# A change to a kernel

A Trainium2 kernel in Tile for eight cores. Each change is traced through the code before it is run; then its result is given, and at the end why.

## The inputs

From the reference program:

~~~python
kernel_name = 'mk_flamingo_gated_d1_seqx_r4_cf25af'
~~~

The reference program's inputs, by name, type and shape, before any split over the cores:

~~~text
x: bfloat16 [16, 512, 256]
ctx_512: bfloat16 [16, 1601, 128]
g_xattn: bfloat16 [1]
g_ffn: bfloat16 [1]
L0_xattn_Wk: bfloat16 [256, 256]
L0_xattn_bk: bfloat16 [256]
L0_xattn_Wq: bfloat16 [256, 256]
L0_xattn_bq: bfloat16 [256]
L0_xattn_Wv: bfloat16 [256, 256]
L0_xattn_bv: bfloat16 [256]
L0_xattn_Wck: bfloat16 [128, 256]
L0_xattn_bck: bfloat16 [256]
L0_xattn_Wcq: bfloat16 [256, 256]
L0_xattn_bcq: bfloat16 [256]
L0_xattn_Wcv: bfloat16 [128, 256]
L0_xattn_bcv: bfloat16 [256]
L0_xattn_Wp: bfloat16 [256, 256]
L0_xattn_bp: bfloat16 [256]
L0_ffn_Wg: bfloat16 [256, 32]
L0_ffn_W1: bfloat16 [32, 256, 128]
L0_ffn_W2: bfloat16 [32, 128, 256]
L0_ffn_W3: bfloat16 [32, 256, 128]
L0_ffn_Ws1: bfloat16 [256, 256]
L0_ffn_Ws2: bfloat16 [256, 256]
L0_ffn_Ws3: bfloat16 [256, 256]
~~~

## The kernel

This version passes the check below.

~~~python
import concourse.bass as bass
import concourse.tile as tile
from concourse import mybir
from concourse.masks import make_identity
from concourse.kernels.custom_comms.mesh import tile_mesh_alltoall_device
F32 = mybir.dt.float32
BF = mybir.dt.bfloat16
I32 = mybir.dt.int32
AF = mybir.ActivationFunctionType
OP = mybir.AluOpType
AX = mybir.AxisListType
PSUM = bass.MemoryType.PSUM
DRAM = bass.MemoryType.DRAM
T, D, NKC, CC, H, E, HID = 512, 256, 1601, 128, 16, 32, 128
NKT = 13
REM = NKC - 12 * 128
BLOCKS = [(0, 0, 256), (0, 256, 256), (1, 0, 256), (1, 256, 128), (1, 384, 128)]
GROUPS = [list(range(8))]
def input_shard_spec():
    return {}
def kernel(tc, ins, outs):
    nc = tc.nc
    V, S, G, PE = nc.vector, nc.scalar, nc.gpsimd, nc.tensor
    out = outs[0]
    pid = nc.partition_id()
    with (
        tc.tile_pool(name="const", bufs=1) as cp,
        tc.tile_pool(name="work", bufs=2) as wk,
        tc.tile_pool(name="probs", bufs=6) as pp,
        tc.tile_pool(name="dram", bufs=2, space=DRAM) as dp,
        tc.tile_pool(name="psS", bufs=2, space=PSUM) as psS,
        tc.tile_pool(name="psA", bufs=1, space=PSUM) as psA,
        tc.tile_pool(name="psY", bufs=1, space=PSUM) as psY,
        tc.tile_pool(name="psM", bufs=2, space=PSUM) as psM,
    ):
        def misc(dt=F32):
            return psM.tile([128, 512] if dt == F32 else [128, 1024], dt, name="m", tag="m")
        xt, cx = [], []
        for b in range(2):
            t = cp.tile([128, 4, D], BF, name=f"x{b}")
            xt.append(t)
            c = cp.tile([128, NKT, CC], BF, name=f"ctx{b}")
            V.memset(c[:, 12, :], 0.0)
            cx.append(c)
        def load_batch(b):
            src = ins["x"][bass.ds(pid * 2 + b, 1)].rearrange("o (t p) d -> p (o t) d", p=128)
            nc.sync.dma_start(out=xt[b][:], in_=src)
            cs = ins["ctx_512"][bass.ds(pid * 2 + b, 1)]
            nc.sync.dma_start(out=cx[b][:, 0:12, :], in_=cs[:, 0:1536, :].rearrange("o (t p) d -> p (o t) d", p=128))
            nc.sync.dma_start(out=cx[b][0:REM, 12, :], in_=cs[:, 1536:NKC, :].rearrange("o p d -> p (o d)"))
        wraw = {}
        def load_w(nm, q):
            w = ins["L0_xattn_" + nm]
            t = cp.tile([128, w.shape[0] // 128, D], BF, name=nm + "r")
            q.dma_start(out=t[:], in_=w.rearrange("(p c) f -> p c f", p=128))
            wraw[nm] = t
        for nm in ("Wq", "Wk", "Wv"):
            load_w(nm, S)
        load_batch(0)
        for nm in ("Wcq", "Wck", "Wcv"):
            load_w(nm, S)
        brow = cp.tile([6, D], BF, name="brow")
        for i, nm in enumerate(("bq", "bk", "bcq", "bck", "bv", "bcv")):
            S.dma_start(out=brow[i : i + 1, :], in_=ins["L0_xattn_" + nm].rearrange("(o f) -> o f", o=1))
        wp = cp.tile([128, 4, D], BF, name="wp")
        V.memset(wp[:], 0.0)
        for j in range(4):
            for s_ in range(2):
                nc.sync.dma_start(
                    out=wp[32 * j : 32 * j + 16, s_::2, :],
                    in_=ins["L0_xattn_Wp"].rearrange("(g j s d) f -> j s d g f", g=2, j=4, s=2, d=16)[j, s_],
                )
        bph = cp.tile([1, D], BF, name="bph")
        nc.sync.dma_start(out=bph[:], in_=ins["L0_xattn_bp"].rearrange("(o f) -> o f", o=1))
        V.tensor_scalar(bph[:], bph[:], 0.5, None, op0=OP.mult)
        nc.sync.dma_start(out=wp[16:17, 0, :], in_=bph[:])
        gx = cp.tile([128, 2], BF, name="gx")
        nc.sync.dma_start(out=gx[:, 0:1], in_=ins["g_xattn"].rearrange("(o f) -> o f", o=1).broadcast_to([128, 1]))
        nc.sync.dma_start(out=gx[:, 1:2], in_=ins["g_ffn"].rearrange("(o f) -> o f", o=1).broadcast_to([128, 1]))
        wg = cp.tile([128, 2, E], BF, name="wg")
        nc.sync.dma_start(out=wg[:], in_=ins["L0_ffn_Wg"].rearrange("(p c) e -> p c e", p=128))
        load_batch(1)
        w1 = cp.tile([128, E + 2, 2, HID], BF, name="w1")
        w3 = cp.tile([128, E + 2, 2, HID], BF, name="w3")
        w2 = cp.tile([128, E + 2, D], BF, name="w2")
        for s in range(2):
            nc.sync.dma_start(out=w1[:, E + s], in_=ins["L0_ffn_Ws1"][:, s * 128 : s * 128 + 128].rearrange("(p c) h -> p c h", p=128))
            nc.sync.dma_start(out=w3[:, E + s], in_=ins["L0_ffn_Ws3"][:, s * 128 : s * 128 + 128].rearrange("(p c) h -> p c h", p=128))
            nc.sync.dma_start(out=w2[:, E + s], in_=ins["L0_ffn_Ws2"][s * 128 : s * 128 + 128, :])
        for e0 in range(0, E, 8):
            nc.sync.dma_start(out=w1[:, e0 : e0 + 8].rearrange("p e c h -> p e (c h)"), in_=ins["L0_ffn_W1"][e0 : e0 + 8].rearrange("e (p c) h -> p e (c h)", p=128))
            nc.sync.dma_start(out=w3[:, e0 : e0 + 8].rearrange("p e c h -> p e (c h)"), in_=ins["L0_ffn_W3"][e0 : e0 + 8].rearrange("e (p c) h -> p e (c h)", p=128))
            nc.sync.dma_start(out=w2[:, e0 : e0 + 8], in_=ins["L0_ffn_W2"][e0 : e0 + 8].rearrange("e h d -> h e d"))
        ident = cp.tile([128, 128], BF, name="ident")
        make_identity(nc, ident[:])
        tri = cp.tile([128, 2, 128], BF, name="tri")
        G.memset(tri[:], 1.0)
        G.affine_select(out=tri[:], in_=tri[:], pattern=[[0, 2], [1, 128]], compare_op=OP.is_ge, fill=0.0, base=0, channel_multiplier=-1)
        tg = cp.tile([128, 2], F32, name="tg")
        S.activation(tg[:], gx[:], AF.Tanh)
        dsum = cp.tile([128, 64], F32, name="dsum")
        G.memset(dsum[:], 0.0)
        bias = cp.tile([128, 2, 4], F32, name="bias")
        for g in range(2):
            mt = misc(BF)
            PE.transpose(mt[:, 0:6], brow[:, g * 128 : (g + 1) * 128], ident[0:6, 0:6])
            V.tensor_copy(bias[:, g, :], mt[:, 0:4])
        brp = cp.tile([6, 4, 4, 32], BF, name="brp")
        G.memset(brp[:], 0.0)
        for g in range(2):
            for s_ in range(2):
                V.tensor_copy(brp[:, 2 * g + s_, :, 0:16], brow[:].rearrange("p (g j s d) -> p g s j d", g=2, j=4, s=2)[:, g, s_])
        bvs = cp.tile([128, 4], F32, name="bvs")
        for g in range(4):
            mt = misc(BF)
            PE.transpose(mt[:, 0:6], brp[:, g].rearrange("p j d -> p (j d)"), ident[0:6, 0:6])
            tb = wk.tile([128, 2], F32, name="tb")
            V.tensor_copy(tb[:], mt[:, 4:6])
            V.tensor_add(bvs[:, g : g + 1], tb[:, 0:1], tb[:, 1:2])
        half = cp.tile([128, 2], F32, name="half")
        hr = cp.tile([128, 4, 2, 16], BF, name="hr")
        G.memset(hr[:], 0.0)
        G.memset(hr[:, :, 0, :], 1.0)
        mt = misc(BF)
        PE.transpose(mt[:, 0:128], hr[:].rearrange("p j s d -> p (j s d)"), ident[:])
        V.tensor_copy(half[:, 0:1], mt[:, 0:1])
        V.tensor_scalar(half[:, 1:2], half[:, 0:1], -1.0, 1.0, op0=OP.mult, op1=OP.add)
        def rsqrt(var, n, nm):
            v = wk.tile([128, n], F32, name="rsv" + nm)
            V.tensor_scalar(v[:], var, 1e-5, None, op0=OP.add)
            ti = wk.tile([128, n], I32, name="rsi" + nm)
            V.tensor_scalar(ti[:], v[:].bitcast(I32), 1, None, op0=OP.logical_shift_right)
            y = wk.tile([128, n], F32, name="rsy" + nm)
            V.tensor_scalar(y[:].bitcast(I32), ti[:], -1.0, float(0x5F3759DF), op0=OP.mult, op1=OP.add)
            a = wk.tile([128, n], F32, name="rsa" + nm)
            for _ in range(4):
                V.tensor_tensor(a[:], y[:], y[:], op=OP.mult)
                V.tensor_tensor(a[:], a[:], v[:], op=OP.mult)
                V.tensor_scalar(a[:], a[:], -0.5, 1.5, op0=OP.mult, op1=OP.add)
                V.tensor_tensor(y[:], y[:], a[:], op=OP.mult)
            return y
        def layernorm(src, n, nm):
            mv = wk.tile([128, n, 2], F32, name="mv" + nm)
            for t in range(n):
                st = wk.tile([128, 6], F32, name="st" + nm)
                V.bn_stats(st[:], src(t))
                V.bn_aggr(mv[:, t, :], st[:])
            r = rsqrt(mv[:, :, 1], n, nm)
            xn = wk.tile([128, n, D], BF, name="xn" + nm, bufs=1)
            for t in range(n):
                V.tensor_scalar(xn[:, t, :], src(t), mv[:, t, 0:1], r[:, t : t + 1], op0=OP.subtract, op1=OP.mult)
            return xn
        kT, kcT, vS, vC, qT, qcT = {}, {}, {}, {}, {}, {}
        va_ready = {}
        def project(b):
            xn = layernorm(lambda t: xt[b][:, t, :], 4, "a")
            xT = wk.tile([128, 2, T], BF, name="xT", bufs=1)
            mt = misc(BF)
            mv_ = mt[:].rearrange("p (c t) -> p c t", c=2)
            for t in range(4):
                for c in range(2):
                    PE.transpose(mv_[:, c, t * 128 : (t + 1) * 128], xn[:, t, :].rearrange("p (d c) -> p c d", c=2)[:, c, :], ident[:])
            V.tensor_copy(xT[:], mv_)
            kT[b] = cp.tile([128, 2, T], BF, name=f"kT{b}")
            qT[b] = cp.tile([128, 4, T], BF, name=f"qT{b}")
            qcT[b] = cp.tile([128, 4, T], BF, name=f"qcT{b}")
            kcT[b] = cp.tile([128, 2, NKT * 128], BF, name=f"kcT{b}")
            vS[b] = cp.tile([128, 4 * H * 17 + 16], BF, name=f"vS{b}")
            vC[b] = cp.tile([128, NKT * H * 17 + 16], BF, name=f"vC{b}")
            vs_ = vS[b][:, 0 : 4 * H * 17].rearrange("p (t h d) -> p t h d", t=4, h=H)
            vc_ = vC[b][:, 0 : NKT * H * 17].rearrange("p (t h d) -> p t h d", t=NKT, h=H)
            G.memset(vS[b][:, 4 * H * 17 :], 0.0)
            G.memset(vC[b][:, NKT * H * 17 :], 0.0)
            G.memset(vs_[:, :, :, 16:17], 1.0)
            G.memset(vc_[:, 0:12, :, 16:17], 1.0)
            G.memset(vc_[:, 12, :, 16:17], 0.0)
            G.memset(vc_[0:REM, 12, :, 16:17], 1.0)
            def proj(nm, g):
                mt = misc()
                for c in range(2):
                    PE.matmul(mt[:], wraw[nm][:, c, g * 128 : (g + 1) * 128], xT[:, c, :], start=(c == 0), stop=(c == 1))
                return mt
            def qp(dst, nm, bi, g):
                mt = proj(nm, g)
                for s_ in range(2):
                    V.tensor_scalar(dst[:, 2 * g + s_, :], mt[:], bias[:, g, bi : bi + 1], half[:, s_ : s_ + 1], op0=OP.add, op1=OP.mult)
            def kp(g):
                mt = proj("Wk", g)
                V.tensor_scalar(kT[b][:, g, :], mt[:], bias[:, g, 1:2], None, op0=OP.add)
            def vproj():
                for t2 in range(2):
                    mt = misc()
                    for t in range(2):
                        for c in range(2):
                            PE.matmul(mt[:, t * 256 : t * 256 + 256], xT[:, c, (t2 * 2 + t) * 128 : (t2 * 2 + t + 1) * 128], wraw["Wv"][:, c, :], start=(c == 0), stop=(c == 1))
                    V.tensor_copy(vs_[:, t2 * 2 : t2 * 2 + 2, :, 0:16].rearrange("p t h d -> p (t h) d"), mt[:].rearrange("p (th d) -> p th d", d=16))
            qp(qT[b], "Wq", 0, 0)
            kp(0)
            vproj()
            ctxT = wk.tile([128, NKT * 128], BF, name="ctxT", bufs=1)
            for k0 in range(0, NKT, 8):
                n = min(8, NKT - k0)
                mt = misc(BF)
                for k in range(n):
                    PE.transpose(mt[:, k * 128 : (k + 1) * 128], cx[b][:, k0 + k, :], ident[:])
                V.tensor_copy(ctxT[:, k0 * 128 : (k0 + n) * 128], mt[:, 0 : n * 128])
            def kc(g):
                for k0 in range(0, NKT * 128, 512):
                    n = min(512, NKT * 128 - k0)
                    mt = misc()
                    PE.matmul(mt[:, 0:n], wraw["Wck"][:, 0, g * 128 : (g + 1) * 128], ctxT[:, k0 : k0 + n], start=True, stop=True)
                    V.tensor_scalar(kcT[b][:, g, k0 : k0 + n], mt[:, 0:n], bias[:, g, 3:4], None, op0=OP.add)
            qp(qcT[b], "Wcq", 2, 0)
            kc(0)
            for k0 in range(0, NKT, 2):
                n = min(2, NKT - k0)
                mt = misc()
                for k in range(n):
                    PE.matmul(mt[:, k * 256 : k * 256 + 256], ctxT[:, (k0 + k) * 128 : (k0 + k + 1) * 128], wraw["Wcv"][:, 0, :], start=True, stop=True)
                V.tensor_copy(vc_[:, k0 : k0 + n, :, 0:16].rearrange("p t h d -> p (t h) d"), mt[:, 0 : n * 256].rearrange("p (th d) -> p th d", d=16))
            qp(qT[b], "Wq", 0, 1)
            kp(1)
            qp(qcT[b], "Wcq", 2, 1)
            kc(1)
        dcol = [0]
        def attention(b, q0, Q):
            yT = wk.tile([128, 4, Q], BF, name=f"yT{Q}", bufs=1)
            for g in range(4):
                acc = psA.tile([128, 2, 256], F32, name="acc")
                for sc in range(2):
                    segs = []
                    if sc == 0:
                        for kt in range((q0 + Q) // 128):
                            lo = max(0, kt * 128 - q0)
                            segs.append((kt, lo, Q - lo, kt * 128 >= q0))
                    else:
                        segs = [(kt, 0, Q, False) for kt in range(NKT)]
                    steps, cur, w = [], [], 0
                    for s in segs:
                        if w + s[2] > 512:
                            steps.append(cur)
                            cur, w = [], 0
                        cur.append((s, w))
                        w += s[2]
                    steps.append(cur)
                    kk, qq, vv = (kT, qT, vS) if sc == 0 else (kcT, qcT, vC)
                    for st in steps:
                        W = st[-1][1] + st[-1][0][2]
                        for hp in range(2):
                            s_ps = psS.tile([128, 2, 512], F32, name="S")
                            for (kt, lo, wd, dg), off in st:
                                for jj in range(2):
                                    r = 32 * (hp * 2 + jj)
                                    PE.matmul(s_ps[:, jj, off : off + wd], kk[b][r : r + 32, g // 2, kt * 128 : (kt + 1) * 128], qq[b][r : r + 32, g, q0 + lo : q0 + lo + wd], start=True, stop=True)
                            P = pp.tile([128, 2, 512], BF, name="P")
                            S.activation(P[:, :, 0:W], s_ps[:, :, 0:W], AF.Exp, scale=0.25)
                            for (kt, lo, wd, dg), off in st:
                                if dg:
                                    G.tensor_tensor(P[:, :, off : off + 128], P[:, :, off : off + 128], tri[:], op=OP.mult)
                            for (kt, lo, wd, dg), off in st:
                                for jj in range(2):
                                    j = hp * 2 + jj
                                    vo = (kt * H + 8 * (g // 2) + 2 * j + g % 2) * 17
                                    PE.matmul(acc[32 * j : 32 * j + 32, sc, lo : lo + wd], vv[b][:, vo : vo + 32], P[:, jj, off : off + wd], start=(kt == segs[0][0]), stop=(kt == segs[-1][0]))
                sh = wk.tile([128, 2, 256], F32, name="sh", bufs=1)
                V.stream_shuffle(sh[:, :, 0:Q], acc[:, :, 0:Q], [16] * 32)
                rc = wk.tile([128, 2, 256], F32, name="rc", bufs=1)
                V.reciprocal(rc[:, :, 0:Q], sh[:, :, 0:Q])
                ty = wk.tile([128, 2, 256], F32, name="ty", bufs=1)
                V.tensor_tensor(ty[:, :, 0:Q], acc[:, :, 0:Q], rc[:, :, 0:Q], op=OP.mult)
                V.scalar_tensor_tensor(yT[:, g, :], ty[:, 0, 0:Q], bvs[:, g : g + 1], ty[:, 1, 0:Q], op0=OP.add, op1=OP.add)
                V.tensor_reduce(dsum[:, dcol[0] : dcol[0] + 1], sh[:, :, 0:Q], axis=AX.XY, op=OP.add)
                V.tensor_reduce(dsum[:, dcol[0] + 1 : dcol[0] + 2], rc[:, :, 0:Q], axis=AX.XY, op=OP.add)
                dcol[0] += 2
            return yT
        sndt = cp.tile([128, 8 * 512], BF, name="snd")
        G.memset(sndt[:], 0.0)
        macc = cp.tile([128, E], F32, name="macc")
        G.memset(macc[:], 0.0)
        def post(b, q0, Q, yT):
            n = Q // 128
            x2 = wk.tile([128, n, D], F32, name=f"x2_{n}")
            for t in range(n):
                mt = misc()
                for g in range(4):
                    PE.matmul(mt[:, 0:D], yT[:, g, t * 128 : (t + 1) * 128], wp[:, g, :], start=(g == 0), stop=(g == 3))
                V.scalar_tensor_tensor(x2[:, t, :], mt[:, 0:D], tg[:, 0:1], xt[b][:, q0 // 128 + t, :], op0=OP.mult, op1=OP.add)
            xn = layernorm(lambda t: x2[:, t, :], n, f"f{n}")
            xT2 = wk.tile([128, 2, Q], BF, name=f"xT2_{n}")
            mt = misc(BF)
            for t in range(n):
                for c in range(2):
                    PE.transpose(mt[:, c * Q + t * 128 : c * Q + (t + 1) * 128], xn[:, t, :].rearrange("p (d c) -> p c d", c=2)[:, c, :], ident[:])
            V.tensor_copy(xT2[:], mt[:, 0 : 2 * Q].rearrange("p (c q) -> p c q", c=2))
            mt = misc()
            for t in range(n):
                for c in range(2):
                    PE.matmul(mt[:, t * E : (t + 1) * E], xT2[:, c, t * 128 : (t + 1) * 128], wg[:, c, :], start=(c == 0), stop=(c == 1))
            lg = wk.tile([128, n, E], F32, name=f"lg{n}")
            V.tensor_copy(lg[:], mt[:, 0 : n * E].rearrange("p (t e) -> p t e", e=E))
            wT = wk.tile([E, Q], BF, name=f"wT{n}")
            mw = misc(BF)
            for t in range(n):
                mx = wk.tile([128, 8], F32, name="mx")
                V.max(mx[:], lg[:, t, :])
                ng = wk.tile([128, 1], F32, name="ng")
                V.tensor_scalar(ng[:], mx[:, 0:1], -1.0, None, op0=OP.mult)
                ex = wk.tile([128, E], F32, name="ex")
                sm = wk.tile([128, 1], F32, name="sm")
                S.activation(ex[:], lg[:, t, :], AF.Exp, bias=ng[:], accum_out=sm[:])
                V.tensor_copy(mx[:, 4:8], mx[:, 0:1].broadcast_to([128, 4]))
                rp = wk.tile([128, E], F32, name="rp")
                V.match_replace(rp[:], mx[:], lg[:, t, :], 3.0e38)
                mk = wk.tile([128, E], F32, name="mk")
                V.tensor_tensor(mk[:], rp[:], lg[:, t, :], op=OP.not_equal)
                G.tensor_tensor(macc[:], macc[:], mk[:], op=OP.add)
                rs = wk.tile([128, 1], F32, name="rs")
                V.reciprocal(rs[:], sm[:])
                wv = wk.tile([128, E], BF, name="wv")
                V.scalar_tensor_tensor(wv[:], ex[:], rs[:], mk[:], op0=OP.mult, op1=OP.mult)
                PE.transpose(mw[0:E, t * 128 : (t + 1) * 128], wv[:], ident[:])
            V.tensor_copy(wT[:], mw[0:E, 0:Q])
            wd = dp.tile([E, Q], BF, name=f"wd{n}")
            nc.sync.dma_start(out=wd[:], in_=wT[:])
            wbt = wk.tile([128, E * 256], BF, name="wb", bufs=1)
            wb = wbt[:, 0 : E * Q].rearrange("p (e q) -> p e q", e=E)
            nc.sync.dma_start(out=wbt[:, 0 : E * Q], in_=wd[:].rearrange("(o e) q -> o (e q)", o=1).broadcast_to([128, E * Q]))
            return x2, xT2, wb
        def ffn(b, q0, Q, x2, xT2, wb):
            n = Q // 128
            y = psY.tile([128, 2, D], F32, name="y")
            order = [E, E + 1] + list(range(E))
            for i, e in enumerate(order):
                h = misc()
                for k, w in enumerate((w1, w3)):
                    for c in range(2):
                        PE.matmul(h[:, k * 256 : k * 256 + Q], w[:, e, c, :], xT2[:, c, :], start=(c == 0), stop=(c == 1))
                th = wk.tile([128, Q], BF, name=f"th{n}", bufs=3)
                S.activation(th[:], h[:, 0:Q], AF.Tanh, scale=0.5)
                u = wk.tile([128, Q], BF, name=f"u{n}", bufs=3)
                V.scalar_tensor_tensor(u[:], th[:], 1.0, h[:, 0:Q], op0=OP.add, op1=OP.mult)
                v = wk.tile([128, Q], BF, name=f"v{n}", bufs=3)
                V.scalar_tensor_tensor(v[:], u[:], 0.5, h[:, 256 : 256 + Q], op0=OP.mult, op1=OP.mult)
                if e < E:
                    gm = wk.tile([128, Q], BF, name=f"g{n}", bufs=3)
                    G.tensor_tensor(gm[:], v[:], wb[:, e, :], op=OP.mult)
                else:
                    gm = v
                for t in range(n):
                    PE.matmul(y[:, t, :], gm[:, t * 128 : (t + 1) * 128], w2[:, e, :], start=(i == 0 and t == 0), stop=(i == E + 1), skip_group_check=True)
            snd = sndt[:, 0 : 8 * n * D].rearrange("p (r f) -> p r f", r=8)
            rcvt = wk.tile([128, 8 * 512], BF, name="rcv", bufs=1)
            rcv = rcvt[:, 0 : 8 * n * D].rearrange("p (r f) -> p r f", r=8)
            V.scalar_tensor_tensor(snd[:, 0, :].rearrange("p (t d) -> p t d", d=D), y[:, 0:n, :], tg[:, 1:2], x2[:], op0=OP.mult, op1=OP.add)
            tile_mesh_alltoall_device(tc, rcv, snd, replica_groups=GROUPS)
            for t in range(n):
                nc.sync.dma_start(
                    out=out.rearrange("(r b) q d -> b q r d", b=2)[b, q0 + t * 128 : q0 + (t + 1) * 128],
                    in_=rcv.rearrange("p r (t d) -> p t r d", d=D)[:, t],
                )
        project(0)
        prev = None
        done_proj1 = False
        for i, blk in enumerate(BLOCKS):
            yT = attention(*blk)
            cur = (blk, post(*blk, yT))
            if i == 0:
                project(1)
            if prev is not None:
                pass
            ffn(*cur[0], *cur[1])
~~~

## The check

Each version is built for the chip and then run in the instruction-level simulator with its race detector on. The run must end, and the outputs must be finite and agree with the reference within bounds. A version can fail by a data race, a semaphore race, a deadlock, NaN or inf, wrong values, a read of memory that it has not written, or a refusal by the build. The simulator fills memory that was never written with NaN and refuses most reads of bytes that still belong to an earlier tile. Tile gives a tile its slot at its first write; tiles of one tag take their slots in the order in which the code first writes them, while other ready work may be reordered; a deadlock over slots is found when the kernel is built.

## Change 1, to the kernel above

~~~diff
--- before.py
+++ after.py
@@ -11,13 +11,26 @@
 AX = mybir.AxisListType
 PSUM = bass.MemoryType.PSUM
 DRAM = bass.MemoryType.DRAM
+ET = mybir.EngineType
 T, D, NKC, CC, H, E, HID = 512, 256, 1601, 128, 16, 32, 128
 NKT = 13
 REM = NKC - 12 * 128
+TINY = 2.0**-43
 BLOCKS = [(0, 0, 256), (0, 256, 256), (1, 0, 256), (1, 256, 128), (1, 384, 128)]
 GROUPS = [list(range(8))]
 def input_shard_spec():
     return {}
+class Unit:
+    def __init__(self, gen, now):
+        self.gen, self.done = gen, False
+        self.now = now
+        self.step(now)
+    def step(self, now):
+        try:
+            self.cost, d = next(self.gen)
+            self.ready = now + d
+        except StopIteration:
+            self.done = True
 def kernel(tc, ins, outs):
     nc = tc.nc
     V, S, G, PE = nc.vector, nc.scalar, nc.gpsimd, nc.tensor
@@ -27,14 +40,20 @@
         tc.tile_pool(name="const", bufs=1) as cp,
         tc.tile_pool(name="work", bufs=2) as wk,
         tc.tile_pool(name="probs", bufs=6) as pp,
-        tc.tile_pool(name="dram", bufs=2, space=DRAM) as dp,
-        tc.tile_pool(name="psS", bufs=2, space=PSUM) as psS,
+        tc.tile_pool(name="dram", bufs=5, space=DRAM) as dp,
+        tc.tile_pool(name="psS", bufs=3, space=PSUM) as psS,
         tc.tile_pool(name="psA", bufs=1, space=PSUM) as psA,
-        tc.tile_pool(name="psY", bufs=1, space=PSUM) as psY,
-        tc.tile_pool(name="psM", bufs=2, space=PSUM) as psM,
+        tc.tile_pool(name="psM", bufs=1, space=PSUM) as psM,
+        tc.manual_schedule(engines={ET.PE, ET.Activation}),
     ):
+        wide = [True, 0]
         def misc(dt=F32):
-            return psM.tile([128, 512] if dt == F32 else [128, 1024], dt, name="m", tag="m")
+            if wide[0]:
+                wide[1] += 1
+                if wide[1] % 4:
+                    t = psS.tile([128, 1024] if dt == F32 else [128, 2048], dt, name="S", tag="S")
+                    return t[:, 0 : 512 if dt == F32 else 1024]
+            return psM.tile([128, 512] if dt == F32 else [128, 1024], dt, name="m", tag="m")[:]
         xt, cx = [], []
         for b in range(2):
             t = cp.tile([128, 4, D], BF, name=f"x{b}")
@@ -62,18 +81,11 @@
         brow = cp.tile([6, D], BF, name="brow")
         for i, nm in enumerate(("bq", "bk", "bcq", "bck", "bv", "bcv")):
             S.dma_start(out=brow[i : i + 1, :], in_=ins["L0_xattn_" + nm].rearrange("(o f) -> o f", o=1))
-        wp = cp.tile([128, 4, D], BF, name="wp")
-        V.memset(wp[:], 0.0)
-        for j in range(4):
-            for s_ in range(2):
-                nc.sync.dma_start(
-                    out=wp[32 * j : 32 * j + 16, s_::2, :],
-                    in_=ins["L0_xattn_Wp"].rearrange("(g j s d) f -> j s d g f", g=2, j=4, s=2, d=16)[j, s_],
-                )
-        bph = cp.tile([1, D], BF, name="bph")
-        nc.sync.dma_start(out=bph[:], in_=ins["L0_xattn_bp"].rearrange("(o f) -> o f", o=1))
-        V.tensor_scalar(bph[:], bph[:], 0.5, None, op0=OP.mult)
-        nc.sync.dma_start(out=wp[16:17, 0, :], in_=bph[:])
+        wp = cp.tile([128, 2, D], BF, name="wp")
+        nc.sync.dma_start(out=wp[:], in_=ins["L0_xattn_Wp"].rearrange("(c p) f -> p c f", p=128))
+        V.tensor_scalar(wp[:], wp[:], TINY, None, op0=OP.mult)
+        bpb = cp.tile([128, D], BF, name="bpb")
+        nc.sync.dma_start(out=bpb[:], in_=ins["L0_xattn_bp"].rearrange("(o f) -> o f", o=1).broadcast_to([128, D]))
         gx = cp.tile([128, 2], BF, name="gx")
         nc.sync.dma_start(out=gx[:, 0:1], in_=ins["g_xattn"].rearrange("(o f) -> o f", o=1).broadcast_to([128, 1]))
         nc.sync.dma_start(out=gx[:, 1:2], in_=ins["g_ffn"].rearrange("(o f) -> o f", o=1).broadcast_to([128, 1]))
@@ -98,25 +110,16 @@
         G.affine_select(out=tri[:], in_=tri[:], pattern=[[0, 2], [1, 128]], compare_op=OP.is_ge, fill=0.0, base=0, channel_multiplier=-1)
         tg = cp.tile([128, 2], F32, name="tg")
         S.activation(tg[:], gx[:], AF.Tanh)
-        dsum = cp.tile([128, 64], F32, name="dsum")
-        G.memset(dsum[:], 0.0)
-        bias = cp.tile([128, 2, 4], F32, name="bias")
+        bpg = cp.tile([128, D], F32, name="bpg")
+        G.tensor_scalar(bpg[:], bpb[:], tg[:, 0:1], None, op0=OP.mult)
+        bias = cp.tile([128, 2, 6], F32, name="bias")
         for g in range(2):
             mt = misc(BF)
             PE.transpose(mt[:, 0:6], brow[:, g * 128 : (g + 1) * 128], ident[0:6, 0:6])
-            V.tensor_copy(bias[:, g, :], mt[:, 0:4])
-        brp = cp.tile([6, 4, 4, 32], BF, name="brp")
-        G.memset(brp[:], 0.0)
-        for g in range(2):
-            for s_ in range(2):
-                V.tensor_copy(brp[:, 2 * g + s_, :, 0:16], brow[:].rearrange("p (g j s d) -> p g s j d", g=2, j=4, s=2)[:, g, s_])
-        bvs = cp.tile([128, 4], F32, name="bvs")
-        for g in range(4):
-            mt = misc(BF)
-            PE.transpose(mt[:, 0:6], brp[:, g].rearrange("p j d -> p (j d)"), ident[0:6, 0:6])
-            tb = wk.tile([128, 2], F32, name="tb")
-            V.tensor_copy(tb[:], mt[:, 4:6])
-            V.tensor_add(bvs[:, g : g + 1], tb[:, 0:1], tb[:, 1:2])
+            V.tensor_copy(bias[:, g, :], mt[:, 0:6])
+        bvs = cp.tile([128, 2], F32, name="bvs")
+        V.tensor_tensor(bvs[:], bias[:, :, 4], bias[:, :, 5], op=OP.add)
+        V.tensor_scalar(bvs[:], bvs[:], 1.0 / TINY, None, op0=OP.mult)
         half = cp.tile([128, 2], F32, name="half")
         hr = cp.tile([128, 4, 2, 16], BF, name="hr")
         G.memset(hr[:], 0.0)
@@ -151,184 +154,275 @@
                 V.tensor_scalar(xn[:, t, :], src(t), mv[:, t, 0:1], r[:, t : t + 1], op0=OP.subtract, op1=OP.mult)
             return xn
         kT, kcT, vS, vC, qT, qcT = {}, {}, {}, {}, {}, {}
-        va_ready = {}
+        done = set()
         def project(b):
             xn = layernorm(lambda t: xt[b][:, t, :], 4, "a")
             xT = wk.tile([128, 2, T], BF, name="xT", bufs=1)
-            mt = misc(BF)
-            mv_ = mt[:].rearrange("p (c t) -> p c t", c=2)
-            for t in range(4):
-                for c in range(2):
-                    PE.transpose(mv_[:, c, t * 128 : (t + 1) * 128], xn[:, t, :].rearrange("p (d c) -> p c d", c=2)[:, c, :], ident[:])
-            V.tensor_copy(xT[:], mv_)
             kT[b] = cp.tile([128, 2, T], BF, name=f"kT{b}")
             qT[b] = cp.tile([128, 4, T], BF, name=f"qT{b}")
             qcT[b] = cp.tile([128, 4, T], BF, name=f"qcT{b}")
             kcT[b] = cp.tile([128, 2, NKT * 128], BF, name=f"kcT{b}")
-            vS[b] = cp.tile([128, 4 * H * 17 + 16], BF, name=f"vS{b}")
-            vC[b] = cp.tile([128, NKT * H * 17 + 16], BF, name=f"vC{b}")
-            vs_ = vS[b][:, 0 : 4 * H * 17].rearrange("p (t h d) -> p t h d", t=4, h=H)
-            vc_ = vC[b][:, 0 : NKT * H * 17].rearrange("p (t h d) -> p t h d", t=NKT, h=H)
-            G.memset(vS[b][:, 4 * H * 17 :], 0.0)
-            G.memset(vC[b][:, NKT * H * 17 :], 0.0)
-            G.memset(vs_[:, :, :, 16:17], 1.0)
-            G.memset(vc_[:, 0:12, :, 16:17], 1.0)
-            G.memset(vc_[:, 12, :, 16:17], 0.0)
-            G.memset(vc_[0:REM, 12, :, 16:17], 1.0)
+            vS[b] = cp.tile([128, 4, H, 17], BF, name=f"vS{b}")
+            vC[b] = cp.tile([128, NKT, H, 17], BF, name=f"vC{b}")
+            G.memset(vS[b][:, :, :, 16:17], TINY)
+            G.memset(vC[b][:, 0:12, :, 16:17], TINY)
+            G.memset(vC[b][:, 12, :, 16:17], 0.0)
+            G.memset(vC[b][0:REM, 12, :, 16:17], TINY)
+            yield 560, 6000
+            mt = misc(BF)
+            mv_ = mt.rearrange("p (c t) -> p c t", c=2)
+            for t in range(4):
+                for c in range(2):
+                    PE.transpose(mv_[:, c, t * 128 : (t + 1) * 128], xn[:, t, :].rearrange("p (d c) -> p c d", c=2)[:, c, :], ident[:])
+            V.tensor_copy(xT[:], mv_)
+            yield 540, 1200
             def proj(nm, g):
                 mt = misc()
                 for c in range(2):
-                    PE.matmul(mt[:], wraw[nm][:, c, g * 128 : (g + 1) * 128], xT[:, c, :], start=(c == 0), stop=(c == 1))
+                    PE.matmul(mt, wraw[nm][:, c, g * 128 : (g + 1) * 128], xT[:, c, :], start=(c == 0), stop=(c == 1))
                 return mt
             def qp(dst, nm, bi, g):
                 mt = proj(nm, g)
                 for s_ in range(2):
-                    V.tensor_scalar(dst[:, 2 * g + s_, :], mt[:], bias[:, g, bi : bi + 1], half[:, s_ : s_ + 1], op0=OP.add, op1=OP.mult)
+                    V.tensor_scalar(dst[:, 2 * g + s_, :], mt, bias[:, g, bi : bi + 1], half[:, s_ : s_ + 1], op0=OP.add, op1=OP.mult)
+                done.add((nm, b, g))
             def kp(g):
                 mt = proj("Wk", g)
-                V.tensor_scalar(kT[b][:, g, :], mt[:], bias[:, g, 1:2], None, op0=OP.add)
-            def vproj():
-                for t2 in range(2):
-                    mt = misc()
-                    for t in range(2):
-                        for c in range(2):
-                            PE.matmul(mt[:, t * 256 : t * 256 + 256], xT[:, c, (t2 * 2 + t) * 128 : (t2 * 2 + t + 1) * 128], wraw["Wv"][:, c, :], start=(c == 0), stop=(c == 1))
-                    V.tensor_copy(vs_[:, t2 * 2 : t2 * 2 + 2, :, 0:16].rearrange("p t h d -> p (t h) d"), mt[:].rearrange("p (th d) -> p th d", d=16))
-            qp(qT[b], "Wq", 0, 0)
-            kp(0)
-            vproj()
+                V.tensor_scalar(kT[b][:, g, :], mt, bias[:, g, 1:2], None, op0=OP.add)
+                done.add(("Wk", b, g))
             ctxT = wk.tile([128, NKT * 128], BF, name="ctxT", bufs=1)
-            for k0 in range(0, NKT, 8):
-                n = min(8, NKT - k0)
+            def cT(k0):
+                n = min(4, NKT - k0)
                 mt = misc(BF)
                 for k in range(n):
                     PE.transpose(mt[:, k * 128 : (k + 1) * 128], cx[b][:, k0 + k, :], ident[:])
                 V.tensor_copy(ctxT[:, k0 * 128 : (k0 + n) * 128], mt[:, 0 : n * 128])
-            def kc(g):
-                for k0 in range(0, NKT * 128, 512):
-                    n = min(512, NKT * 128 - k0)
-                    mt = misc()
-                    PE.matmul(mt[:, 0:n], wraw["Wck"][:, 0, g * 128 : (g + 1) * 128], ctxT[:, k0 : k0 + n], start=True, stop=True)
-                    V.tensor_scalar(kcT[b][:, g, k0 : k0 + n], mt[:, 0:n], bias[:, g, 3:4], None, op0=OP.add)
-            qp(qcT[b], "Wcq", 2, 0)
-            kc(0)
-            for k0 in range(0, NKT, 2):
+            def kc(g, k0):
+                n = min(4, NKT - k0)
+                mt = misc()
+                PE.matmul(mt[:, 0 : n * 128], wraw["Wck"][:, 0, g * 128 : (g + 1) * 128], ctxT[:, k0 * 128 : (k0 + n) * 128], start=True, stop=True)
+                V.tensor_scalar(kcT[b][:, g, k0 * 128 : (k0 + n) * 128], mt[:, 0 : n * 128], bias[:, g, 3:4], None, op0=OP.add)
+                for k in range(k0, k0 + n):
+                    done.add(("Wck", b, g, k))
+            def vc(k0):
                 n = min(2, NKT - k0)
                 mt = misc()
                 for k in range(n):
                     PE.matmul(mt[:, k * 256 : k * 256 + 256], ctxT[:, (k0 + k) * 128 : (k0 + k + 1) * 128], wraw["Wcv"][:, 0, :], start=True, stop=True)
-                V.tensor_copy(vc_[:, k0 : k0 + n, :, 0:16].rearrange("p t h d -> p (t h) d"), mt[:, 0 : n * 256].rearrange("p (th d) -> p th d", d=16))
+                V.tensor_copy(vC[b][:, k0 : k0 + n, :, 0:16].rearrange("p t h d -> p (t h) d"), mt[:, 0 : n * 256].rearrange("p (th d) -> p th d", d=16))
+                for k in range(k0, k0 + n):
+                    done.add(("Wcv", b, k))
+            qp(qT[b], "Wq", 0, 0)
+            yield 540, 1500
+            kp(0)
+            yield 280, 1000
+            cT(0)
+            yield 540, 800
+            qp(qcT[b], "Wcq", 2, 0)
+            yield 280, 1500
+            kc(0, 0)
+            for t2 in range(2):
+                yield 540, 1000
+                mt = misc()
+                for t in range(2):
+                    for c in range(2):
+                        PE.matmul(mt[:, t * 256 : t * 256 + 256], xT[:, c, (t2 * 2 + t) * 128 : (t2 * 2 + t + 1) * 128], wraw["Wv"][:, c, :], start=(c == 0), stop=(c == 1))
+                V.tensor_copy(vS[b][:, t2 * 2 : t2 * 2 + 2, :, 0:16].rearrange("p t h d -> p (t h) d"), mt.rearrange("p (th d) -> p th d", d=16))
+                done.add(("Wv", b, t2 * 2))
+                done.add(("Wv", b, t2 * 2 + 1))
+            for k0 in range(0, NKT, 4):
+                if k0:
+                    yield 280, 1000
+                    cT(k0)
+                    yield 280, 800
+                    kc(0, k0)
+                for k in range(k0, min(NKT, k0 + 4), 2):
+                    yield 280, 1000
+                    vc(k)
+            yield 540, 1000
             qp(qT[b], "Wq", 0, 1)
+            yield 540, 1500
             kp(1)
+            yield 540, 1000
             qp(qcT[b], "Wcq", 2, 1)
-            kc(1)
-        dcol = [0]
-        def attention(b, q0, Q):
-            yT = wk.tile([128, 4, Q], BF, name=f"yT{Q}", bufs=1)
+            for k0 in range(0, NKT, 4):
+                yield 280, 1000
+                kc(1, k0)
+        now = [0.0]
+        units = []
+        proj_units = {}
+        def add_unit(gen):
+            u = Unit(gen, now[0])
+            units.append(u)
+            return u
+        def run_units(budget, span):
+            end = now[0] + span
+            while True:
+                for u in units:
+                    if not u.done and u.ready <= now[0] and u.cost <= budget:
+                        budget -= u.cost
+                        u.step(now[0] + 600)
+                        break
+                else:
+                    break
+            now[0] = end
+            units[:] = [u for u in units if not u.done]
+        def need(key):
+            u = proj_units[key[1]]
+            while key not in done:
+                u.step(now[0])
+                now[0] += 600
+        steps, cur, w = [], [], 0
+        for bi, (b, q0, Q) in enumerate(BLOCKS):
             for g in range(4):
-                acc = psA.tile([128, 2, 256], F32, name="acc")
-                for sc in range(2):
-                    segs = []
-                    if sc == 0:
-                        for kt in range((q0 + Q) // 128):
-                            lo = max(0, kt * 128 - q0)
-                            segs.append((kt, lo, Q - lo, kt * 128 >= q0))
-                    else:
-                        segs = [(kt, 0, Q, False) for kt in range(NKT)]
-                    steps, cur, w = [], [], 0
-                    for s in segs:
-                        if w + s[2] > 512:
+                segs = [(0, kt, max(0, kt * 128 - q0)) for kt in range((q0 + Q) // 128)] + [(1, kt, 0) for kt in range(NKT)]
+                for si, (sc, kt, lo) in enumerate(segs):
+                    last = si == len(segs) - 1
+                    while lo < Q:
+                        n = min(Q - lo, 512 - w)
+                        dg = sc == 0 and q0 + lo == kt * 128
+                        cur.append((bi, g, sc, kt, lo, n, w, dg, last and lo + n == Q, si == 0 and lo == 0))
+                        w += n
+                        lo += n
+                        if w == 512:
                             steps.append(cur)
                             cur, w = [], 0
-                        cur.append((s, w))
-                        w += s[2]
-                    steps.append(cur)
-                    kk, qq, vv = (kT, qT, vS) if sc == 0 else (kcT, qcT, vC)
-                    for st in steps:
-                        W = st[-1][1] + st[-1][0][2]
-                        for hp in range(2):
-                            s_ps = psS.tile([128, 2, 512], F32, name="S")
-                            for (kt, lo, wd, dg), off in st:
-                                for jj in range(2):
-                                    r = 32 * (hp * 2 + jj)
-                                    PE.matmul(s_ps[:, jj, off : off + wd], kk[b][r : r + 32, g // 2, kt * 128 : (kt + 1) * 128], qq[b][r : r + 32, g, q0 + lo : q0 + lo + wd], start=True, stop=True)
-                            P = pp.tile([128, 2, 512], BF, name="P")
-                            S.activation(P[:, :, 0:W], s_ps[:, :, 0:W], AF.Exp, scale=0.25)
-                            for (kt, lo, wd, dg), off in st:
-                                if dg:
-                                    G.tensor_tensor(P[:, :, off : off + 128], P[:, :, off : off + 128], tri[:], op=OP.mult)
-                            for (kt, lo, wd, dg), off in st:
-                                for jj in range(2):
-                                    j = hp * 2 + jj
-                                    vo = (kt * H + 8 * (g // 2) + 2 * j + g % 2) * 17
-                                    PE.matmul(acc[32 * j : 32 * j + 32, sc, lo : lo + wd], vv[b][:, vo : vo + 32], P[:, jj, off : off + wd], start=(kt == segs[0][0]), stop=(kt == segs[-1][0]))
-                sh = wk.tile([128, 2, 256], F32, name="sh", bufs=1)
-                V.stream_shuffle(sh[:, :, 0:Q], acc[:, :, 0:Q], [16] * 32)
-                rc = wk.tile([128, 2, 256], F32, name="rc", bufs=1)
-                V.reciprocal(rc[:, :, 0:Q], sh[:, :, 0:Q])
-                ty = wk.tile([128, 2, 256], F32, name="ty", bufs=1)
-                V.tensor_tensor(ty[:, :, 0:Q], acc[:, :, 0:Q], rc[:, :, 0:Q], op=OP.mult)
-                V.scalar_tensor_tensor(yT[:, g, :], ty[:, 0, 0:Q], bvs[:, g : g + 1], ty[:, 1, 0:Q], op0=OP.add, op1=OP.add)
-                V.tensor_reduce(dsum[:, dcol[0] : dcol[0] + 1], sh[:, :, 0:Q], axis=AX.XY, op=OP.add)
-                V.tensor_reduce(dsum[:, dcol[0] + 1 : dcol[0] + 2], rc[:, :, 0:Q], axis=AX.XY, op=OP.add)
-                dcol[0] += 2
-            return yT
-        sndt = cp.tile([128, 8 * 512], BF, name="snd")
-        G.memset(sndt[:], 0.0)
+        if cur:
+            steps.append(cur)
+        yqs = {}
+        x2s = {}
+        def normalise(bi, g, acc):
+            b, q0, Q = BLOCKS[bi]
+            n = Q // 128
+            if g == 0:
+                yqs[bi] = wk.tile([128, n, D], BF, name=f"yq{n}")
+            rc = wk.tile([128, 2, 2, 4], F32, name="rc")
+            V.reciprocal(rc[:, 0:n], acc[:, 0:n, :, :, 16])
+            ty = wk.tile([128, 2, 2, 4, 16], F32, name="ty")
+            V.tensor_tensor(ty[:, 0:n].rearrange("p a b c d -> p (a b c) d"), acc[:, 0:n, :, :, 0:16].rearrange("p a b c d -> p (a b c) d"), rc[:, 0:n].rearrange("p a b c -> p (a b c)").unsqueeze(2).broadcast_to([128, n * 8, 16]), op=OP.mult)
+            for t in range(n):
+                dst = yqs[bi][:, t, :].rearrange("p (g r s d) -> p g s r d", g=2, r=4, s=2)[:, g // 2, g % 2]
+                V.tensor_tensor(dst, ty[:, t, 0], ty[:, t, 1], op=OP.add)
+            if g == 3:
+                add_unit(post(bi))
+        def emit_S(st):
+            sp = [psS.tile([128, 1024], F32, name="S", tag="S")[:].rearrange("p (h q) -> p h q", h=2) for _ in range(2)]
+            for bi, g, sc, kt, lo, n, off, dg, last, first in st:
+                b, q0, Q = BLOCKS[bi]
+                need(("Wq" if sc == 0 else "Wcq", b, g // 2))
+                need(("Wk", b, g // 2) if sc == 0 else ("Wck", b, g // 2, kt))
+            for bi, g, sc, kt, lo, n, off, dg, last, first in st:
+                b, q0, Q = BLOCKS[bi]
+                kk, qq = (kT, qT) if sc == 0 else (kcT, qcT)
+                for j in range(4):
+                    r = 32 * j
+                    PE.matmul(sp[j // 2][:, j % 2, off : off + n], kk[b][r : r + 32, g // 2, kt * 128 : (kt + 1) * 128], qq[b][r : r + 32, g, q0 + lo : q0 + lo + n], start=True, stop=True)
+            return sp
+        def emit_exp(st, sp):
+            W = st[-1][6] + st[-1][5]
+            Ps = []
+            for hp in range(2):
+                P = pp.tile([128, 2, 512], BF, name="P")
+                Ps.append(P)
+                S.activation(P[:, :, 0:W], sp[hp][:, :, 0:W], AF.Exp, scale=0.25)
+            for s in st:
+                if s[7]:
+                    for P in Ps:
+                        G.tensor_tensor(P[:, :, s[6] : s[6] + 128], P[:, :, s[6] : s[6] + 128], tri[:], op=OP.mult)
+            return Ps
+        avq = []
+        accs = {}
+        def emit_AV():
+            while avq:
+                (bi, g, sc, kt, lo, n, off, dg, last, first), Ps = avq.pop(0)
+                b, q0, Q = BLOCKS[bi]
+                need(("Wv" if sc == 0 else "Wcv", b, kt))
+                if first:
+                    accs[0] = psA.tile([128, 2, 2, 4, 17], F32, name="acc")
+                vv = vS if sc == 0 else vC
+                for i in range(n // 128):
+                    for j in range(4):
+                        PE.matmul(accs[0][:, lo // 128 + i, sc, j, :], Ps[j // 2][:, j % 2, off + i * 128 : off + (i + 1) * 128], vv[b][:, kt, 8 * (g // 2) + 2 * j + g % 2, :], start=(first and i == 0 and j == 0), stop=(last and i == n // 128 - 1), skip_group_check=True)
+                if last:
+                    normalise(bi, g, accs[0])
+                    return
         macc = cp.tile([128, E], F32, name="macc")
         G.memset(macc[:], 0.0)
-        def post(b, q0, Q, yT):
+        def post(bi):
+            b, q0, Q = BLOCKS[bi]
             n = Q // 128
-            x2 = wk.tile([128, n, D], F32, name=f"x2_{n}")
-            for t in range(n):
-                mt = misc()
-                for g in range(4):
-                    PE.matmul(mt[:, 0:D], yT[:, g, t * 128 : (t + 1) * 128], wp[:, g, :], start=(g == 0), stop=(g == 3))
-                V.scalar_tensor_tensor(x2[:, t, :], mt[:, 0:D], tg[:, 0:1], xt[b][:, q0 // 128 + t, :], op0=OP.mult, op1=OP.add)
+            yq = yqs[bi]
+            xb = wk.tile([128, n, D], F32, name=f"xb{n}")
+            for t in range(n):
+                G.tensor_tensor(xb[:, t, :], xt[b][:, q0 // 128 + t, :], bpg[:], op=OP.add)
+            yield 80 * 2 * n, 1200
+            yT = wk.tile([128, 2, Q], BF, name=f"yT{n}")
+            mt = misc(BF)
+            for t in range(n):
+                for c in range(2):
+                    PE.transpose(mt[:, c * Q + t * 128 : c * Q + (t + 1) * 128], yq[:, t, c * 128 : (c + 1) * 128], ident[:])
+            for c in range(2):
+                V.tensor_scalar(yT[:, c, :], mt[:, c * Q : (c + 1) * Q], bvs[:, c : c + 1], None, op0=OP.add)
+            yield 280 * n, 1000
+            x2 = cp.tile([128, n, D], F32, name=f"x2_{bi}")
+            mt = misc()
+            for t in range(n):
+                for c in range(2):
+                    PE.matmul(mt[:, t * D : (t + 1) * D], yT[:, c, t * 128 : (t + 1) * 128], wp[:, c, :], start=(c == 0), stop=(c == 1))
+            V.scalar_tensor_tensor(x2[:], mt[:, 0 : n * D].rearrange("p (t d) -> p t d", d=D), tg[:, 0:1], xb[:], op0=OP.mult, op1=OP.add)
             xn = layernorm(lambda t: x2[:, t, :], n, f"f{n}")
-            xT2 = wk.tile([128, 2, Q], BF, name=f"xT2_{n}")
+            yield 80 * 2 * n, 5500
+            xT2 = cp.tile([128, 2, Q], BF, name=f"xT2_{bi}")
             mt = misc(BF)
             for t in range(n):
                 for c in range(2):
                     PE.transpose(mt[:, c * Q + t * 128 : c * Q + (t + 1) * 128], xn[:, t, :].rearrange("p (d c) -> p c d", c=2)[:, c, :], ident[:])
             V.tensor_copy(xT2[:], mt[:, 0 : 2 * Q].rearrange("p (c q) -> p c q", c=2))
+            yield 60 * n, 900
             mt = misc()
             for t in range(n):
                 for c in range(2):
                     PE.matmul(mt[:, t * E : (t + 1) * E], xT2[:, c, t * 128 : (t + 1) * 128], wg[:, c, :], start=(c == 0), stop=(c == 1))
             lg = wk.tile([128, n, E], F32, name=f"lg{n}")
             V.tensor_copy(lg[:], mt[:, 0 : n * E].rearrange("p (t e) -> p t e", e=E))
-            wT = wk.tile([E, Q], BF, name=f"wT{n}")
-            mw = misc(BF)
-            for t in range(n):
-                mx = wk.tile([128, 8], F32, name="mx")
-                V.max(mx[:], lg[:, t, :])
-                ng = wk.tile([128, 1], F32, name="ng")
-                V.tensor_scalar(ng[:], mx[:, 0:1], -1.0, None, op0=OP.mult)
-                ex = wk.tile([128, E], F32, name="ex")
-                sm = wk.tile([128, 1], F32, name="sm")
-                S.activation(ex[:], lg[:, t, :], AF.Exp, bias=ng[:], accum_out=sm[:])
-                V.tensor_copy(mx[:, 4:8], mx[:, 0:1].broadcast_to([128, 4]))
+            mx = wk.tile([128, n, 8], F32, name=f"mx{n}")
+            ng = wk.tile([128, n], F32, name=f"ng{n}")
+            for t in range(n):
+                V.max(mx[:, t, :], lg[:, t, :])
+            V.tensor_scalar(ng[:], mx[:, :, 0], -1.0, None, op0=OP.mult)
+            yield 0, 1500
+            ex = wk.tile([128, n, E], F32, name=f"ex{n}")
+            sm = wk.tile([128, n], F32, name=f"sm{n}")
+            for t in range(n):
+                S.activation(ex[:, t, :], lg[:, t, :], AF.Exp, bias=ng[:, t : t + 1], accum_out=sm[:, t : t + 1])
+            wv = wk.tile([128, n, E], BF, name=f"wv{n}")
+            rs = wk.tile([128, n], F32, name=f"rs{n}")
+            V.reciprocal(rs[:], sm[:])
+            for t in range(n):
+                V.tensor_copy(mx[:, t, 4:8], mx[:, t, 0:1].broadcast_to([128, 4]))
                 rp = wk.tile([128, E], F32, name="rp")
-                V.match_replace(rp[:], mx[:], lg[:, t, :], 3.0e38)
+                V.match_replace(rp[:], mx[:, t, :], lg[:, t, :], 3.0e38)
                 mk = wk.tile([128, E], F32, name="mk")
                 V.tensor_tensor(mk[:], rp[:], lg[:, t, :], op=OP.not_equal)
                 G.tensor_tensor(macc[:], macc[:], mk[:], op=OP.add)
-                rs = wk.tile([128, 1], F32, name="rs")
-                V.reciprocal(rs[:], sm[:])
-                wv = wk.tile([128, E], BF, name="wv")
-                V.scalar_tensor_tensor(wv[:], ex[:], rs[:], mk[:], op0=OP.mult, op1=OP.mult)
-                PE.transpose(mw[0:E, t * 128 : (t + 1) * 128], wv[:], ident[:])
+                V.scalar_tensor_tensor(wv[:, t, :], ex[:, t, :], rs[:, t : t + 1], mk[:], op0=OP.mult, op1=OP.mult)
+            yield 80 * n, 3000
+            wT = wk.tile([E, Q], BF, name=f"wT{n}")
+            mw = misc(BF)
+            for t in range(n):
+                PE.transpose(mw[0:E, t * 128 : (t + 1) * 128], wv[:, t, :], ident[:])
             V.tensor_copy(wT[:], mw[0:E, 0:Q])
-            wd = dp.tile([E, Q], BF, name=f"wd{n}")
+            wd = dp.tile([E, Q], BF, name=f"wd{bi}", bufs=1)
             nc.sync.dma_start(out=wd[:], in_=wT[:])
+            x2s[bi] = (x2, xT2, wd)
+        def ffn(bi):
+            b, q0, Q = BLOCKS[bi]
+            x2, xT2, wd = x2s[bi]
+            n = Q // 128
             wbt = wk.tile([128, E * 256], BF, name="wb", bufs=1)
             wb = wbt[:, 0 : E * Q].rearrange("p (e q) -> p e q", e=E)
             nc.sync.dma_start(out=wbt[:, 0 : E * Q], in_=wd[:].rearrange("(o e) q -> o (e q)", o=1).broadcast_to([128, E * Q]))
-            return x2, xT2, wb
-        def ffn(b, q0, Q, x2, xT2, wb):
-            n = Q // 128
-            y = psY.tile([128, 2, D], F32, name="y")
+            y = psA.tile([128, 2, D], F32, name="y", tag="acc")
             order = [E, E + 1] + list(range(E))
             for i, e in enumerate(order):
                 h = misc()
@@ -348,24 +442,47 @@
                     gm = v
                 for t in range(n):
                     PE.matmul(y[:, t, :], gm[:, t * 128 : (t + 1) * 128], w2[:, e, :], start=(i == 0 and t == 0), stop=(i == E + 1), skip_group_check=True)
-            snd = sndt[:, 0 : 8 * n * D].rearrange("p (r f) -> p r f", r=8)
-            rcvt = wk.tile([128, 8 * 512], BF, name="rcv", bufs=1)
-            rcv = rcvt[:, 0 : 8 * n * D].rearrange("p (r f) -> p r f", r=8)
-            V.scalar_tensor_tensor(snd[:, 0, :].rearrange("p (t d) -> p t d", d=D), y[:, 0:n, :], tg[:, 1:2], x2[:], op0=OP.mult, op1=OP.add)
-            tile_mesh_alltoall_device(tc, rcv, snd, replica_groups=GROUPS)
-            for t in range(n):
-                nc.sync.dma_start(
-                    out=out.rearrange("(r b) q d -> b q r d", b=2)[b, q0 + t * 128 : q0 + (t + 1) * 128],
-                    in_=rcv.rearrange("p r (t d) -> p t r d", d=D)[:, t],
-                )
-        project(0)
-        prev = None
-        done_proj1 = False
-        for i, blk in enumerate(BLOCKS):
-            yT = attention(*blk)
-            cur = (blk, post(*blk, yT))
-            if i == 0:
-                project(1)
-            if prev is not None:
-                pass
-            ffn(*cur[0], *cur[1])
+            send(bi, y)
+        sndt = cp.tile([128, 8 * 256], BF, name="snd")
+        G.memset(sndt[:], 0.0)
+        def send(bi, y):
+            b, q0, Q = BLOCKS[bi]
+            x2 = x2s[bi][0]
+            n = Q // 128
+            snd = sndt[:].rearrange("p (r f) -> p r f", r=8)
+            for t in range(n):
+                rcvt = wk.tile([128, 8 * 256], BF, name="rcv", bufs=1)
+                rcv = rcvt[:].rearrange("p (r f) -> p r f", r=8)
+                V.scalar_tensor_tensor(snd[:, 0, :], y[:, t, :], tg[:, 1:2], x2[:, t, :], op0=OP.mult, op1=OP.add)
+                tile_mesh_alltoall_device(tc, rcv, snd, replica_groups=GROUPS)
+                nc.sync.dma_start(out=out.rearrange("(r b) q d -> b q r d", b=2)[b, q0 + t * 128 : q0 + (t + 1) * 128], in_=rcv)
+        proj_units[0] = Unit(project(0), 0.0)
+        sp = emit_S(steps[0])
+        Ps = emit_exp(steps[0], sp)
+        add_unit(proj_units[0].gen and iter(()))
+        units.append(proj_units[0])
+        wide[0] = False
+        for i in range(len(steps)):
+            prev = (steps[i], Ps)
+            if i + 1 < len(steps):
+                if any(BLOCKS[s[0]][0] == 1 for s in steps[i + 1]) and 1 not in proj_units:
+                    proj_units[1] = add_unit(project(1))
+                sp = emit_S(steps[i + 1])
+            emit_AV()
+            avq += [(s, Ps) for s in steps[i]]
+            if i == 4:
+                proj_units[1] = add_unit(project(1))
+            run_units(800, 1808)
+            if i + 1 < len(steps):
+                Ps = emit_exp(steps[i + 1], sp)
+        while avq:
+            emit_AV()
+        wide[0] = True
+        while units:
+            u = units[0]
+            if u.done:
+                units.pop(0)
+            else:
+                u.step(now[0])
+        for bi in range(len(BLOCKS)):
+            ffn(bi)
~~~

### Trace

1. Hunks in order.
 - Header: `ET`, `TINY = 2.0**-43`, class `Unit` (generator with `cost`, `ready`).
 - Pools: `dram` bufs 5, `psS` bufs 3, `psY` gone, `psM` bufs 1, and `tc.manual_schedule` for PE and Activation. `misc` draws from tag `S` three times in four while `wide[0]`, else from tag `m`.
 - Weights: `wp` becomes `[128, 2, D]` scaled by `TINY`; `bpb`/`bpg` added; `brp`, `bph`, `dsum` removed; `bias` six columns; `bvs` `[128, 2]`.
 - `project` becomes a generator with yields. `xT` and `ctxT` keep `bufs=1`. The V ones column holds `TINY`.
 - New `run_units`, `need`, packed `steps`, `normalise`, `emit_S`, `emit_exp`, `emit_AV`.
 - `post` becomes a generator; `ffn` runs at the end; `y` shares tag `acc`; `send` works one 128-row tile at a time.
 - Driver loop interleaves all of it.

2. PSUM. An `S` tile is 1024 × 4 = 4096 bytes, two banks, and three slots make 6. `acc` is 2·2·4·17·4 = 1088 bytes and `y` is 2048, one bank. `m` is 2048, one bank. The total is 8 of 8, which fits.

3. SBUF growth. Const: −1024 (`wp`) −512 (`bph`) −4096 (`snd`) −1024 (`brp`) −256 (`dsum`) −128 (V tails) +512 +1024 (`bpb`, `bpg`) +8192 (`x2_*`) +4096 (`xT2_*`), about +6.8 KB. Work: −3072 (`yT`) −6144 (`sh`, `rc`, `ty`) −6144 (`x2`) −3072 (`xT2`) −4096 (`rcv`), then +3072 (`yq`) +2176 (`rc`, `ty`) +6144 (`xb`) +3072 (`yT`), about −8.1 KB. Routing tiles add under 1 KB. The net is near zero against a version that fits.

4. Is the `TINY` arithmetic sound? Column 16 accumulates TINY·denominator, so `rc` is 2^43/denominator, and `yq` is the attention result times 2^43. `bvs` is multiplied by `1.0 / TINY` and `wp` by `TINY`, so the product returns to scale. Powers of two are exact in bf16 and the exponents are in range. Head `8*(g//2)+2*j+g%2` matches the `(g r s d)` view with r=j, s=g%2. Closed.

5. Does accumulation in `acc` lose partial sums? `start=(first and i == 0 and j == 0)` fires once per group. The Trainium skill's PSUM page says the first such matmul clears bits over the whole bank in the quadrants written. M is 128, so all four are cleared, and later first writes at other columns overwrite. Closed.

6. Packing. Block 0, group 0 has 256+128 self columns and 13·256 cross columns, 3712 in all. step0 = kt0(256), kt1(128), cross kt0(128). step1 = cross kt0 to kt2, step2 = kt2–kt4, step3 = 4–6, step4 = 6–8, step5 = 8–10, step6 = 10–12, step7 = kt12's last 128 plus group 1's start. The diagonal flag `q0 + lo == kt * 128` marks only the first 128 columns. Probability tiles: at most three steps live × 2 = 6 slots. Closed.

7. `emit_S` calls `psS.tile` before `need`. Does that hold a slot during step 0's projections? The slot comes at the first write, which is after `need`. Closed.

8. Are `xT` and `ctxT`, each with one slot, free when `project(1)` writes them? `project(0)` still reads `xT` in its late chunks `qp(qT[b], "Wq", 0, 1)`, `kp(1)`, `qp(qcT[b], "Wcq", 2, 1)`. This depends on the order in which units are emitted, which is deterministic Python, so the clock is run by hand.

9. Before the loop, `need` for step0 takes six chunks, ending with `kc(0, 0)`; now = 3600, next ready 4000.
 - i=0: nothing ready; now 5408.
 - i=1: step2 needs Wck 4, six chunks (both V projections, vc 0, vc 2, cT 4, kc 4); now 9008, ready 9408; nothing run; now 10816.
 - i=2: vc 4; now 12624.
 - i=3: step4 needs Wck 8: vc 6, cT 8, kc 8; now 14424, ready 14824; now 16232.
 - i=4: `project(1)` added, ready 16232+6000 = 22232, cost 560. vc 8 runs; now 18040.
 - i=5: step6 needs Wck 12: vc 10, cT 12, kc 12; now 19840, ready 20240; now 21648.
 - i=6: vc 12 runs, next ready 23248; `project(1)` is not ready; now 23456.
 - i=7: `qp(qT, "Wq", 0, 1)` runs at cost 540; it yields `540, 1500`, ready 23456+600+1500 = 25556. `project(1)` is ready but 560 > 260 left. now 25264.
 - i=8: `project(0)` is not ready, since 25556 > 25264. `project(1)` is ready and 560 ≤ 800, so it runs: eight transposes into `misc(BF)`, then `V.tensor_copy(xT[:], mv_)`.

10. Could a `need` have forced `kp(1)` earlier? It is keyed on g//2 = 1, first wanted by group 2, at column 7424, step 14. `emit_AV` through i=8 wants only Wv and Wcv, all done. So `kp(1)` and the second `Wcq` chunk are emitted after i=8.

11. Consequence. The `xT` of batch 1 needs the single slot, whose release waits for every accessor of batch 0's `xT`, including the PE matmuls of `kp(1)` and Wcq g=1. PE order is fixed by `manual_schedule`, and those matmuls follow batch 1's transposes. They write `misc()` with `wide[0]` False, so tag `m`, one slot. That slot is held by the transposes' tile until the Vector copy into `xT` reads it. The copy waits for the `xT` slot, the slot waits for `kp(1)`, and `kp(1)` waits for `m`: a cycle. Reordering on Vector cannot break it, because tiles of tag `m` are first written in code order.

12. Remaining places. `ctxT` could have a similar overlap: `kc(1, k0)` of batch 0 comes still later than `kp(1)`. `yq{n}` has two slots and the posts finish well within two blocks. `need` terminates, since every key is added by some chunk. `Unit` on `iter(())` sets only `done`, and `not u.done` short-circuits. `ty`'s multiply has one PSUM operand. No earlier refusal shows in the printed lines.

13. Forecast: the slot cycle through `xT` and `m` at i=8 is certain, being fixed by the emission order and independent of timing on the chip. It should be met when the kernel is built, as a deadlock, before any value is compared.

Verdict before the run: it deadlocks (chance of passing: 5 in 100).

### Result

The version deadlocked.

~~~text
concourse.bass_interp.DeadlockException: Deadlock detected!
Tile xb2_3872 (needed by I-3873, InstTensorTensor from kernel.py::357) is waiting for a slot of tag 'xb2' (without tag= or offset=, a tile's tag is its name) of pool 'work' (bufs=2); all of that tag's slots are held by xb2_1520, xb2_2789.
Tile xT_565 (needed by I-734, InstTensorCopy from kernel.py::177) is waiting for a slot of tag 'xT' (without tag= or offset=, a tile's tag is its name) of pool 'work' (bufs=1); all of that tag's slots are held by xT_260.
Tile m_778 (needed by I-779, InstMatmult from kernel.py::182) is waiting for a slot of tag 'm' (without tag= or offset=, a tile's tag is its name) of pool 'psM' (bufs=1); all of that tag's slots are held by m_725.
If the tiles on a line above must be live at the same time, raise bufs= for their tag or give some of them another tag.
Core 0, ins I-780, InstMatmult from kernel.py::182 deadlocked waiting for instruction I-779, InstMatmult from kernel.py::182 to start in instruction I-780
Core 0, ins I-781, InstTensorScalarPtr from kernel.py::191 deadlocked waiting for instruction I-780, InstMatmult from kernel.py::182 to complete in instruction I-781
Core 0, ins I-788, InstMatmult from kernel.py::319 deadlocked waiting for instruction I-780, InstMatmult from kernel.py::182 to start in instruction I-788
Core 0, ins I-789, InstMatmult from kernel.py::319 deadlocked waiting for instruction I-788, InstMatmult from kernel.py::319 to start in instruction I-789
Core 0, ins I-790, InstMatmult from kernel.py::319 deadlocked waiting for instruction I-789, InstMatmult from kernel.py::319 to start in instruction I-790
Core 0, ins I-792, InstMatmult from kernel.py::319 deadlocked waiting for instruction I-789, InstMatmult from concourse/kernels
~~~

## Trying a fix

Step 11 of the trace found this cycle. `xT_565`, for the copy I-734, waits for `xT_260`; `m_778`, for I-779 in `proj`, waits for `m_725`, batch 1's transposes. `xb2_3872` likely only queues behind stalled posts. The repair must emit batch 0's last `xT` reads first.

~~~diff
--- before.py
+++ after.py
@@ -471,5 +471,5 @@
             emit_AV()
             avq += [(s, Ps) for s in steps[i]]
-            if i == 4:
+            if proj_units[0].done and 1 not in proj_units:
                 proj_units[1] = add_unit(project(1))
             run_units(800, 1808)
~~~

By the trace's clock `project(0)` ends at i=14, so `project(1)` starts at i=15, after every read of batch 0's `xT` and `ctxT` is emitted. It ends near i=49, before batch 1's first step, 62; `need` covers a delay. A second `xT` slot would cost 2048 bytes per partition where little seems free; this adds none. The post of block 0 gets budget by i=43, before `yq2` recurs. Faults in the unrun accumulation or tail remain possible. Chance of passing: 77 in 100.

The patched version passed the check.

The pass confirms that starting `project(1)` after `project(0)` ends cures the fault in the check; no chip ran it. The clock values in the forecast were not printed by the run. "The repair must emit batch 0's last `xT` reads first" is too strong: a second `xT` slot would open the ring too, if space allows. Given up is the overlap of batch 1's early chunks with batch 0's late ones, the layer norm included.

## Why change 1 failed

The deciding rule is the slot rule stated with the check: a slot is given at the first write, and tiles of one tag are first written in code order. With `manual_schedule` fixing TensorE's order, nothing can move batch 0's late projections ahead of batch 1's transposes, whose tile holds the one slot of tag `m` that those projections need. Before the change, `project(0)` ran whole before `project(1)`, so every read of the old `xT` was emitted before the new tile's first write.

On a chip. The build stops while the instructions are being ordered, so no program exists and nothing reaches a chip.

The trace in hindsight. Steps 9 to 11 decided it, and they hold.

Step 10's "at column 7424, step 14" is right: two groups of 3712 columns end at 7424, and step 14 covers columns 7168 to 7679.

Step 2's 8 banks, and step 9's `now` values, recount correctly.

Step 12's "`yq{n}` has two slots and the posts finish well within two blocks" does not speak of `xb{n}`, which the result's `xb2` line names. It rested on an estimate, and the failing run does not contradict it, since the posts likely stood behind the ring. Step 12 also allowed an overlap on `ctxT`: step 9's clock, carried on, emits batch 0's last `kc(1, k0)` at i=14, before batch 1's `cT(0)`, so that overlap does not arise. The patched version's pass settles, within the check, the doubts on `xb2`, the `TINY` scaling and the accumulation in `acc`.

To carry over. When a change turns sequential phases into interleaved generators under a fixed engine order, run the scheduler's clock by hand and find, for every tag whose slots are reused, whether the last reader of the tile that gives up its slot is emitted before the new tile's first write. Where it is emitted later, see whether that reader waits, through engine order or another tag's slot, for that write; if it does, the two deadlock.
